# A change to a kernel

A Trainium2 kernel in raw Bass. Each change is traced through the code before it is run; then its result is given, and at the end why.

## The inputs

The reference program's inputs, by name, type and shape:

~~~text
x: float32 [16, 256, 320]
ctx_2048: float32 [16, 256, 512]
fside_S_0: float32 [256]
L0_xattn_Wq: float32 [320, 320]
L0_xattn_Wk: float32 [512, 320]
L0_xattn_Wv: float32 [512, 320]
L0_xattn_Wk_ip: float32 [512, 320]
L0_xattn_Wv_ip: float32 [512, 320]
L0_xattn_Wout: float32 [320, 320]
L0_xattn_bout: float32 [320]
L1_xattn_W_q: float32 [320, 320]
L1_xattn_W_k: float32 [512, 320]
L1_xattn_W_v: float32 [512, 320]
L1_xattn_W_k_ip: float32 [512, 320]
L1_xattn_W_v_ip: float32 [512, 320]
L1_xattn_W_out: float32 [320, 320]
L1_xattn_b_out: float32 [320]
~~~

## The kernel

This version passes the check below. Parts that the changes do not touch are left out, as marked.

~~~python
from contextlib import ExitStack
import concourse.bass as bass
from concourse import mybir
F32 = mybir.dt.float32
F32R = mybir.dt.float32r
I32 = mybir.dt.int32
ALU = mybir.AluOpType
ACT = mybir.ActivationFunctionType
AX = mybir.AxisListType
B, S, C, CD, H, D = 16, 256, 320, 512, 20, 16
T = 256
HG = 4
NGRP = H // HG
SLOT = 32
CK, CC = 112, (0, 112, 208)
TWICE = 3 * CK - C
CO, TWICE_O = (0, 112, 209), 3 * CK - C - 1
MT = [(0, 112), (112, 112), (224, 96)]
OF_GROUP = ((0,), (0, 1), (1,), (1, 2), (2,))
KC = CD // 128
Q_PARTS = (0, 1, 0)
K_PARTS = (0, 0, 1)
KQ, KM = 65, 65
STACKS = 2 * len(Q_PARTS)
LEAD, ROWS = 11, 2
SCALE = float(D) ** -0.5
EPS = 1e-12
ROOT_STEPS, ROOT_SEED = 12, float(0x5f3759df)
NP = 8
S1, G1 = B * H, B * NGRP
T0, T1 = -2 * H, 2 * S1 + 4 * H
NT0, NI0, NV0, TRK0 = 77, T - 77, D + 1, KM + 4
NT, NI, NV, TRK1 = T - 4, 4, D + 6, KM + 2
N2 = NT - 128
NIP = B * NI
NS, NZ = 4, 6
AT0 = dict(q=(-9, -5, -1), k=(-8, -4, 0), spill=(-7, -3, 1), x_in=-22, xts=-14, c_in=-15, cts=-1, tl=2, norm=3, g0=3, tpt=4,
           sem=6, v=(10, 14, 18), xb_in=53, num=44, hst=49, htl=50, om=(63, 66), y=(64, 67), yt=(72, 73), out=69, out_t=74)
AT1 = dict(q=(0, 4, 9), k=(1, 5, 10), spill=(2, 6, 11), x_in=-22, xts=-9, c_in=-15, ctn=-4, cts=-2, v=(6, 8), gr=(12, 13), gl=(13, 14),
           vip_in=38, vip=46, cmb=48, rs=((48, 49, 50, 51, 52, 53), (48, 49, 50, 51, 52, 53)), inv=56, f0=60, f2=61, sub=64, tx=65, sum=68, f1=71,
           ptt=72, hst=(74, 76), htl=(75, 77), om=(78, 82), y=(79, 83), out=84, xb_in=66)
OWN0 = {0: dict(q=(-9, -9, -9), cts=1), B - 3: dict(om=(62, 66), y=(63, 67), out=68, yt=(74, 75), out_t=76),
         B - 2: dict(om=(62, 63), y=(63, 64), out=65, yt=(74, 76), out_t=77),
         B - 1: dict(hst=54, htl=55, om=(62, 74), y=(63, 75), out=76, yt=(76, 78), out_t=79, xb_in=58)}
LATE1 = {B - 3: dict(om=(77, 79), y=(78, 80), out=81),
         B - 2: dict(cmb=46, rs=((46, 47, 48, 49, 50, 51), (46, 47, 48, 49, 50, 51)), inv=52, f0=53, f2=54, sub=55, tx=56, sum=57, f1=58, ptt=59,
                     hst=(60, 62), htl=(61, 63), om=(66, 68), y=(67, 69), out=70, xb_in=62),
         B - 1: dict(cmb=46, rs=((46, 47, 48, 49, 50, 51), (46, 47, 48, 49, 50, 51)), inv=52, f0=52, f2=53, sub=53, tx=53, sum=54, f1=54, ptt=55,
                     hst=(57, 58), htl=(58, 59), om=(59, 60), y=(60, 61), out=(60, 61), xb_in=35)}
NORM, ONCE, VALL_OUT = -9, -17, -6
ROOTS = tuple(range(2 * H, 2 * H + 32, 4))
FILL0, WV0, WO0 = 4 - H, (3 - H, 4 - H), 6
WQ_IN, WQ_HI, WQ_LO = S1 - 39, S1 - 35, S1 - 34
WK_IN, WK_HI, WK_LO = S1 - 38, S1 - 33, S1 - 32
WV_IN, WV_HI, WV_LO = S1 - 28, S1 - 24, S1 - 23
WO_IN, WO_HI, WO_LO = S1 + 35, S1 + 41, (S1 + 43, S1 + 46, S1 + 49)
MASKS_IN, SMALL = S1 - 21, S1 - 19
ONES_OF = (S1 - 18, S1 + 2)
def of0(t, off):
    b, r = divmod(t - off, H)
    return b + 1 if r == 0 and 0 <= b + 1 < B else None
def of1(t, off):
    return of0(t - S1, off)
def at0(t, name, *at):
    for b in range(B):
        off = OWN0.get(b, AT0).get(name, AT0[name])
        for n in at:
            off = off[n]
        if t == off + H * (b - 1):
            return b
    return None
def slot1(b, name, *at):
    off = LATE1.get(b, AT1).get(name, AT1[name])
    for n in at:
        off = off[n]
    return off
def at1(t, name, *at):
    for b in range(B):
        if t - S1 == slot1(b, name, *at) + H * (b - 1):
            return b
    return None
def both(t, off0, off1):
    return fore(of0(t, off0), of1(t, off1))
def fore(b0, b1):
    return [b for b in (b0, None if b1 is None else B + b1) if b is not None]
def due_group(t, off, lo=0, hi=2 * G1):
    g, r = divmod(t - off, HG)
    return g if r == 0 and lo <= g < hi else None
def stacked(b):
    return 16 * STACKS * b + (16 if b > B else 0)
def mrows(g):
    return 16 * (g // 2 + 1)
class Ring:
    def __init__(self, banks):
        self.banks, self.freed, self.until, self.bank = banks, [None] * len(banks), [T0] * len(banks), {}
    def take(self, key, freed, until, among):
        n = min(range(among), key=lambda i: self.until[i])
        free, self.freed[n], self.until[n] = self.freed[n], freed, until
        self.bank[key] = self.banks[n]
        return self.bank[key], free
def product(e, out, pairs):
    for n, (lhs, rhs) in enumerate(pairs):
        ins = e.matmul(out, lhs, rhs, start=(n == 0), stop=(n == len(pairs) - 1))
    return ins
def product3(e, out, lhs, rhs, cut_l, cut_r, chunks):
    return product(e, out, [(cut_l(lhs[i], c), cut_r(rhs[j], c)) for c in range(chunks) for i, j in ((0, 0), (1, 0), (0, 1))])
def semaphores(nc, ctx, names):
    return {n: ctx.enter_context(nc.semaphore("s_" + n)) for n in names.split()}
def whole(w_dr):
    return w_dr.rearrange("(k p) n -> p k n", p=128)
def build(nc, ctx, a, parts_h, sel_h, rows_h, vall, x1, x1_t, out):
    def tiles(stack):
        def sb(name, shape, dt=F32):
            return stack.enter_context(nc.sbuf_tensor(name, shape, dt))
        def pair(name, shape):
            return sb(name + "H", shape, F32R), sb(name + "L", shape, F32R)
        return sb, pair
    with ExitStack() as raw:
        sb, _ = tiles(raw)
        WQR, WKR, WVR, WOR = ([sb(f"{n}R{i}", [128, k, C]) for i in range(2)] for n, k in (("WQ", 3), ("WK", KC), ("WV", KC), ("WO", 3)))
    sb, pair = tiles(ctx)
    WQ, WK, WV, WO = pair("WQ", [128, 3, C]), pair("WK", [128, KC, C]), pair("WV", [128, KC, C]), pair("WO", [128, 3, C])
    IDENT, MASK, HALF = sb("IDENT", [128, 128]), sb("MASK", [128, 2]), sb("HALF", [128, NIP])
    XT, XTS = sb("XT", [128, 3, S]), pair("XTS", [128, 3, S])
    CT, CTS = sb("CT", [128, KC, T]), pair("CTS", [128, KC, T])
    QKF, PARTS = sb("QKF", [128, 3, 2 * S]), sb("PARTS", [128, 3, 2, 2 * S], F32R)
    QS, KS = sb("QS", [TRK0, H, S], F32R), sb("KS", [TRK0, H, T], F32R)
    MX, MN, NH = sb("MX", [128, 2, 2, 2 * HG]), sb("MN", [128, 2, 2, 4 * HG], F32R), sb("NH", [128, 2, 8 * HG])
    P, PVS = sb("P", [128, NP, 2 * S]), sb("PVS", [128, 2 * S])
    HS, HT, XB = sb("HS", [128, 2, C + 1]), pair("HT", [128, 3, S]), sb("XB", [128, 2, C])
    VB = sb("VB", [128, 2, 2, H, SLOT])
    KIP, RN = sb("KIP", [128, 3, NIP]), sb("RN", [128, 2, NIP])
    ZS = [sb(f"ZS{k}", [128, S]) for k in range(3)]
    with ExitStack() as first:
        sb, pair = tiles(first)
        with ExitStack() as raw:
            WVIR = [raw.enter_context(nc.sbuf_tensor(f"WVIR{i}", [128, KC, C], F32)) for i in range(2)]
        WVI = pair("WVI", [128, KC, C])
        VA, TA, ST = sb("VA", [NT0, 2, H, SLOT]), sb("TA", [128, 2, 2 * S]), sb("ST", [128, 2, 2 * S])
        SN, TMP = sb("SN", [128, 2, 2, NI0]), sb("TMP", [128, 2, 2, NI0])
        G0, TP, TPT, TPM = sb("G0", [NT0, T]), sb("TP", [128, 2, NT0]), sb("TPT", [NT0, S]), sb("TPM", [128, 4, 2])
# ... lines 142 to 144 left out
        YT = sb("YT", [128, 3, S])
    with ExitStack() as second:
        sb, pair = tiles(second)
        PH = sb("PH", [128, NS, 2 * S], F32R)
# ... lines 149 to 151 left out
        SC, RZ = sb("SC", [128, 3, 2, 80]), sb("RZ", [128, 2, H])
        sb("in_va", [128, 118])
        VIP = sb("VIP", [80, 2, C + 1])
        PM, ZP = sb("PM", [128, 2, 2 * S]), sb("ZP", [128, 2, 2 * S])
        GH, GL = sb("GH", [128, 2, 3, 128], F32R), sb("GL", [128, 2, 3, 128], F32R)
# ... lines 157 to 159 left out
        PT, FM = sb("PT", [80, S]), sb("FM", [128, 3, 2, H])
    ZS += [PVS[:, S:2 * S]]
    def bank(name):
        return ctx.enter_context(nc.psum_tensor(name, [128, 512], F32))
    NAT = [bank(f"NAT{k}") for k in range(2)]
    TR = [bank(f"TR{k}") for k in range(2)]
    PV = bank("PV")
    ring = Ring([bank(f"MISC{k}") for k in range(2)] + [bank("GP")])
    def gp_bank(s):
        return (NAT + [ring.banks[2]])[max(s - S1 + LEAD, -1) % 3]
    def take(key, freed, t, slots=None):
        return ring.take(key, freed, t + (slots or (1.3 if t < S1 else 0.8)), 3 if t < S1 - 2 else 2)
    flat = P[:, :, :].rearrange("p r n -> p (r n)")
    ki_raw, vi_raw = (flat[:, n:n + KC * C].rearrange("p (k n) -> p k n", n=C) for n in (0, KC * C))
    CIP, SQ = (flat[:, n:n + KC * NIP].rearrange("p (k n) -> p k n", n=NIP) for n in (2 * KC * C, 2 * KC * C + KC * NIP))
    ONES, VALL = flat[:, 3072:3200], flat[0:NIP, 3200:3200 + C]
    q = semaphores(nc, ctx, "w_q w_k w_v w_o w_rest sel x_in c_in xn_in spilled0 spilled1 spilled2 stack0 stack1 stack2 stack3 stack4 "
                   "mrow0 mrow1 mxw0 mxw1 store store_t fill clear clear_q w_hi w_lo xt_hi xt_lo ct_hi ct_lo qk qk_f qk_hi qk_lo "
                   "tl tpm texp tp tpt tpts g0 g0s snm sn stm st vm v nat mx nh nm tr sum exp pv pvs ont on "
                   "rec num hs hst ht_hi ht_lo om y yt yts w_cip w_ip once once_s once_q norm rn vall_out "
                   "sel_h clear1 w1_q w1_k w1_v w1_o w1_m w1_hi w1_lo ready pads vfix gr vc gh gl ctn vip_in vip sc tail ph pm gp zp zs "
                   "cmb xl_in g0z fill0 nrm fu fexp tx ptt pt")
    FILLS = 6
    block = ctx.enter_context(nc.Block())
    XL = XT[:, :, :].rearrange("p c s -> p (c s)")[:, 0:2 * C].rearrange("p (a c) -> p a c", c=C)
    def of_v(b):
        return 3 * min(b, B) + 2 * max(b - B, 0)
    def heads_of(b):
        return ON1[:, b % 2, :, :].rearrange("p a (h s) -> p a h s", s=NV)
    def tr_free(e, s):
        if s >= 2:
            e.wait_ge(q["sum"] if s - 2 < S1 else q["exp"], s - 1)
    def root_step(e, b, n):
        z, y, w = NRM[:, 0, :, :], NRM[:, 1, :, :], NRM[:, 2, :, :]
        if n == 0:
            if b == 0:
                e.wait_ge(q["hs"], B)
                e.wait_ge(q["pv"], G1)
            e.wait_ge(q["on"], G1 + NGRP * (b + 1))
            e.tensor_scalar(z, heads_of(b)[:, :, :, D + 5], 1e-30, None, ALU.max).then_inc(q["nrm"], 1)
            return
# ... lines 201 to 203 left out
        elif n == 2:
            e.tensor_scalar(y.bitcast(I32), w.bitcast(I32), -1.0, ROOT_SEED, ALU.mult, ALU.add).then_inc(q["nrm"], 1)
        elif n % 3 == 0:
            e.tensor_tensor(w, y, z, ALU.mult).then_inc(q["nrm"], 1)
        elif n % 3 == 1:
            e.scalar_tensor_tensor(w, w, -0.5, y, ALU.mult, ALU.mult).then_inc(q["nrm"], 1)
        else:
            e.scalar_tensor_tensor(y, w, 1.5, y, ALU.add, ALU.mult).then_inc(q["nrm"], 1)
    def parts_low(e, b, m):
        mn = MT[m][1]
        e.tensor_tensor(PARTS[0:mn, m, 1, :], QKF[0:mn, m, :], PARTS[0:mn, m, 0, :].bitcast(F32), ALU.subtract).then_inc(q["qk_lo"], 1)
    @block.tensor
    def _(e):
        for t in range(T0, T1):
            for off, lo, hi, width in ((HG + 4, 0, G1, 4), (HG + 5, G1, 2 * G1, 2)):
                g = due_group(t, off, lo, hi)
                if g is not None:
                    k, free = take(("on", g), (q["on"], g + 1), t, 0.5)
                    e.wait_ge(*free)
                    e.wait_ge(q["pvs"], g + 1)
# ... lines 224 to 227 left out
            if b is not None:
                for i in range(2):
# ... lines 230 to 233 left out
                    for c, c0 in enumerate(CO):
                        ins = e.transpose(k[0:CK, c * 128:(c + 1) * 128], HS[:, i, c0:c0 + CK], IDENT[:, :])
                    ins.then_inc(q["hst"], 1)
            b = of0(t, AT0["sem"])
            if b is not None:
# ... lines 239 to 446 left out
            for n, off in enumerate(AT1["v"]):
                b = of1(t, off)
                if b is not None:
# ... lines 450 to 452 left out
                    if b == 0 and n == 0:
                        e.wait_ge(q["w1_lo"], 3)
                    product3(e, k[0:w_n, 0:C], CTS, WV, lambda x, c: x[:, c, t0:t0 + w_n], lambda y, c: y[:, c, :], KC).then_inc(q["vm"], 1)
            for n, off in enumerate(AT1["gr"]):
                b = of1(t, off)
                if b is not None:
                    k, free = take(("gr", b, n), (q["gl"], 3 * b + (2, 3)[n]), t, 1.4)
                    e.wait_ge(*free)
                    if n == 0:
                        product3(e, k[:, 0:T], CTS, CTS, lambda x, c: x[:, c, 0:128], lambda y, c: y[:, c, :], KC).then_inc(q["gr"], 1)
                    else:
                        product3(e, k[0:N2, 0:128], CTS, CTS, lambda x, c: x[:, c, 128:NT], lambda y, c: y[:, c, 128:T], KC).then_inc(q["gr"], 1)
            if t == NORM:
                k, free = take("rnm", (q["rn"], 1), t)
                e.wait_ge(*free)
                e.wait_ge(q["once_q"], 1)
                e.wait_ge(q["fill"], FILLS)
                product(e, k[:, 0:NIP], [(ONES, SQ[:, c, :]) for c in range(KC)]).then_inc(q["norm"], 1)
            if t == ONCE:
                k, free = take("kip", (q["once_s"], 2), t)
                e.wait_ge(*free)
                e.wait_ge(q["w_ip"], 32)
                for m, (m0, mn) in enumerate(MT):
                    ins = product(e, k[0:mn, m * NIP:(m + 1) * NIP], [(ki_raw[:, c, m0:m0 + mn], CIP[:, c, :]) for c in range(KC)])
                ins.then_inc(q["once"], 1)
                k, free = take("vall", (q["once_s"], 3), t)
                e.wait_ge(*free)
                product(e, k[0:NIP, 0:C], [(CIP[:, c, :], vi_raw[:, c, :]) for c in range(KC)]).then_inc(q["once"], 1)
    @block.scalar
    def _(e):
# ... lines 483 to 488 left out
        for t in range(T0, T1):
            s = t + LEAD - 1 - S1
            if 0 <= s < S1:
                b, h = divmod(s, H)
                if s == 0:
                    e.wait_ge(q["pv"], G1 - NGRP)
                if h == 0 and b >= 3:
                    e.wait_ge(q["fu"], 8 * (b - 3) + 2)
                e.wait_ge(q["mx"], S1 + s + 1)
                e.mul(SC[:, b % 3, :, NI * h:NI * h + NI], NAT[s % 2][:, :].rearrange("p (a t) -> p a t", a=2)[:, :, NT:T], SCALE).then_inc(q["sc"], 1)
            g = due_group(t, HG + 4, 0, G1)
            if g is not None:
# ... lines 501 to 504 left out
                e.copy(ON0[:, b % 2, :, :, :].rearrange("p v a (h s) -> p (v a) h s", s=NV0)[:, :, HG * hg:HG * hg + HG, :],
                       ring.bank["on", g][:, :].rearrange("p (v h s) -> p v h s", v=4, s=SLOT)[:, :, :, 0:NV0]).then_inc(q["on"], 1)
            g = due_group(t, HG + 5, G1)
            if g is not None:
# ... lines 509 to 524 left out
            b = of0(t, AT0["sem"])
            if b is not None:
# ... lines 527 to 531 left out
                e.wait_ge(q["stm"], b + 1)
                e.copy(ST[:, b % 2, :], ring.bank["st", b][:, :]).then_inc(q["st"], 1)
            s = t
            if 0 <= s < 2 * S1:
# ... lines 536 to 544 left out
                else:
                    e.wait_ge(q["tr"], s + 1)
                    e.activation(P[:, s % NP, :], TR[s % 2][:, :], ACT.Exp, scale=SCALE).then_inc(q["exp"], 1)
                    if s - S1 >= NS:
                        e.wait_ge(q["gp"], s - S1 - NS + 1)
                        e.wait_ge(q["pm"], s - S1 - NS + 1)
                    e.wait_ge(q["exp"], s + 1)
                    e.copy(PH[:, s % NS, :], P[:, s % NP, :]).then_inc(q["ph"], 1)
            for off, lo, hi, width in ((HG + 1, 0, G1, 2 * S), (HG + 3, G1, 2 * G1, S)):
                g = due_group(t, off, lo, hi)
# ... lines 555 to 557 left out
                    e.wait_ge(q["pv"], g + 1)
                    e.copy(PVS[:, 0:width], PV[:, 0:width]).then_inc(q["pvs"], 1)
            for m in range(3):
                for b in both(t, AT0["k"][m], AT1["k"][m]):
                    mn, k, w = MT[m][1], ring.bank["qk", b, m], S + T if b < B else S + NT
                    if b and m == 0:
                        e.wait_ge(q["qk_lo"], 3 * b)
                        if b <= B:
                            e.wait_ge(q["tl"], b)
                        if b == B:
                            e.wait_ge(q["once_s"], 2)
                    if b:
                        e.wait_ge(q[f"spilled{m}"], 32 * b)
                    e.wait_ge(q["qk"], 3 * b + m + 1)
                    if b < B:
                        e.copy(QKF[0:mn, m, 0:w], k[0:mn, 0:w]).then_inc(q["qk_f"], 1)
                        e.copy(PARTS[0:mn, m, 0, 0:w], k[0:mn, 0:w]).then_inc(q["qk_hi"], 1)
                    else:
                        ip = KIP[0:mn, m, NI * (b - B):NI * (b - B) + NI]
                        e.copy(QKF[0:mn, m, w:S + T], ip)
                        e.copy(QKF[0:mn, m, 0:w], k[0:mn, 0:w])
                        e.copy(PARTS[0:mn, m, 0, w:S + T], ip)
                        e.copy(PARTS[0:mn, m, 0, 0:w], k[0:mn, 0:w]).then_inc(q["qk_hi"], 1)
            b = at1(t, "sub")
            if b is not None:
                if b:
                    e.wait_ge(q["fu"], 8 * b)
                e.wait_ge(q["fu"], 8 * b + 4)
                e.activation(FU[:, 4, :, :], FU[:, 3, :, :], ACT.Exp).then_inc(q["fexp"], 1)
            b = at1(t, "ptt")
            if b is not None:
                if b == 0:
                    e.wait_ge(q["store_t"], 48 * B)
                else:
                    e.wait_ge(q["hst"], 2 * (B + b))
                e.wait_ge(q["ptt"], b + 1)
                e.copy(PT[:, :], ring.bank["ptt", b][0:80, 0:S]).then_inc(q["pt"], 1)
            for i in range(2):
                b = at1(t, "hst", i)
                if b is not None:
                    b += B
                    if b:
                        e.wait_ge(q["om"], 2 * (b - 1) + i + 1)
                    e.wait_ge(q["hst"], 2 * b + i + 1)
                    e.copy(HT[0][0:CK, :, i * 128:(i + 1) * 128],
                           ring.bank["hst", b, i][0:CK, 0:384].rearrange("p (c q) -> p c q", c=3)).then_inc(q["ht_hi"], 1)
            for i in range(2):
                b = at0(t, "yt", i)
                if b is not None:
                    if b and i == 0:
                        e.wait_ge(q["store_t"], 48 * b)
                    e.wait_ge(q["yt"], 2 * b + i + 1)
                    e.copy(YT[0:CK, :, i * 128:(i + 1) * 128],
                           ring.bank["yt", b, i][0:CK, 0:384].rearrange("p (c q) -> p c q", c=3)).then_inc(q["yts"], 1)
            for c in range(3):
                for b in both(t, AT0["xts"] + c, AT1["xts"] + c):
# ... lines 614 to 665 left out
            for n, off in enumerate(AT1["v"]):
                b = of1(t, off)
                if b is not None:
                    w_n = (128, N2)[n]
                    if n == 0:
                        if b < 2:
                            e.wait_ge(q["vfix"], 3 * (b + 1))
                        else:
                            e.wait_ge(q["pv"], G1 + NGRP * (b - 1))
                    e.wait_ge(q["vm"], of_v(B + b) + n + 1)
                    e.copy(VB[0:w_n, b % 2, n, :, 0:D], ring.bank["v", B + b, n][0:w_n, 0:C].rearrange("p (h d) -> p h d", d=D)).then_inc(q["v"], 1)
            for n, off in enumerate(AT1["gr"]):
                b = of1(t, off)
                if b is not None:
                    k, p = ring.bank["gr", b, n], b % 2
                    w_n, c0 = ((128, NT), (N2, N2))[n]
                    if n == 0:
                        if b == 0:
                            e.wait_ge(q["pads"], 4)
                        if b >= 2:
                            e.wait_ge(q["gp"], H * (b - 1))
                    e.wait_ge(q["gr"], 2 * b + n + 1)
                    e.copy(VB[0:w_n, p, n, :, D + 1:D + 5], k[0:w_n, c0:c0 + 4].unsqueeze(1).broadcast_to([w_n, H, 4])).then_inc(q["vc"], 1)
                    if n == 0:
                        e.copy(GH[:, p, 0, :], k[:, 0:128]).then_inc(q["gh"], 1)
                        e.mul(GH[:, p, 1, 0:N2], k[:, 128:NT], 2.0).then_inc(q["gh"], 1)
                    else:
                        e.copy(GH[0:N2, p, 2, 0:N2], k[0:N2, 0:N2]).then_inc(q["gh"], 1)
            if t == WV0[0]:
                e.wait_ge(q["w_v"], 32)
                e.copy(WV[0][:, :, :], WVR[1][:, :, :]).then_inc(q["w_hi"], 1)
            if t == WV0[1]:
                e.copy(WVI[0][:, :, :], WVIR[1][:, :, :]).then_inc(q["w_hi"], 1)
            if t == WO0:
                e.wait_ge(q["clear"], 2)
                e.wait_ge(q["w_o"], 64)
                e.copy(WO[0][0:CK, :, :], WOR[1][0:CK, :, :]).then_inc(q["w_hi"], 1)
            if t == ONCE:
                e.wait_ge(q["once"], 1)
                k = ring.bank["kip"]
                e.copy(KIP[0:112, 0:2, :], k[0:112, 0:2 * NIP].rearrange("p (m n) -> p m n", m=2)).then_inc(q["once_s"], 1)
                e.copy(KIP[0:96, 2, :], k[0:96, 2 * NIP:3 * NIP]).then_inc(q["once_s"], 1)
                e.wait_ge(q["once"], 2)
                e.copy(VALL, ring.bank["vall"][0:NIP, 0:C]).then_inc(q["once_s"], 1)
            if t == WQ_HI:
                e.wait_ge(q["w1_q"], 48)
                e.wait_ge(q["clear1"], 1)
                e.copy(WQ[0][0:CK, :, :], WQR[1][0:CK, :, :]).then_inc(q["w1_hi"], 1)
            if t == WK_HI:
                e.wait_ge(q["w1_k"], 16)
                e.copy(WK[0][:, :, :], WKR[1][:, :, :]).then_inc(q["w1_hi"], 1)
            if t == WV_HI:
                e.wait_ge(q["w1_v"], 16)
                e.copy(WV[0][:, :, :], WVR[1][:, :, :]).then_inc(q["w1_hi"], 1)
            if t == WO_HI:
                e.wait_ge(q["w1_o"], 64)
                e.wait_ge(q["clear1"], 2)
                e.copy(WO[0][0:CK, :, :], WOR[1][0:CK, :, :]).then_inc(q["w1_hi"], 1)
    @block.vector
    def _(e):
        e.memset(WQR[1][0:TWICE, 2, :], 0.0).then_inc(q["clear"], 1)
        e.memset(WOR[1][0:TWICE_O, 2, :], 0.0).then_inc(q["clear"], 1)
        e.wait_ge(q["w_hi"], 1)
        e.tensor_tensor(WQ[1][0:CK, :, :], WQR[1][0:CK, :, :], WQ[0][0:CK, :, :].bitcast(F32), ALU.subtract).then_inc(q["w_lo"], 1)
        for c in range(3):
            e.wait_ge(q["xt_hi"], c + 1)
            e.tensor_tensor(XTS[1][0:CK, c, :], XT[0:CK, c, :], XTS[0][0:CK, c, :].bitcast(F32), ALU.subtract).then_inc(q["xt_lo"], 1)
        e.memset(G0[:, :], 0.0).then_inc(q["g0z"], 1)
        e.memset(KS[0:KQ, :, :].bitcast(F32), 0.0).then_inc(q["clear"], 1)
        for t in range(T0, T1):
# ... lines 736 to 747 left out
                        e.tensor_tensor(GL[:, p, 0, :], k[:, 0:128], GH[:, p, 0, :].bitcast(F32), ALU.subtract).then_inc(q["gl"], 1)
# ... lines 749 to 751 left out
                        e.tensor_tensor(GL[0:N2, p, 2, 0:N2], k[0:N2, 0:N2], GH[0:N2, p, 2, 0:N2].bitcast(F32), ALU.subtract).then_inc(q["gl"], 1)
# ... lines 753 to 769 left out
                    e.tensor_tensor(x[:, i, :], ring.bank["om", b, i][:, 0:C], x[:, i, :], ALU.add).then_inc(q["y"], 1)
# ... lines 771 to 824 left out
            F = [FU[:, k, :, :].rearrange("p a (h n) -> p a h n", n=4) for k in range(5)]
# ... lines 826 to 894 left out
                e.tensor_tensor(ZP[:, s % 2, :], gp_bank(s)[:, :], PM[:, s % 2, :], ALU.mult).then_inc(q["zp"], 1)
# ... lines 896 to 907 left out
            if b is not None:
                if b:
                    e.wait_ge(q["hs"], b)
                e.wait_ge(q["on"], NGRP * (b + 1))
                for v in range(2):
                    e.reciprocal(R1[:, v, :, :], ON0[:, b % 2, v, :, :].rearrange("p a (h s) -> p a h s", s=NV0)[:, :, :, D]).then_inc(q["rec"], 1)
# ... lines 914 to 932 left out
            if t == FILL0:
                e.wait_ge(q["fill0"], 2)
                e.memset(VA[:, :, :, D:D + 1], 1.0).then_inc(q["fill"], 1)
                e.wait_ge(q["w_rest"], 3 * 16)
                e.tensor_copy(VB[:, :, 0, :, D], IPONE[:, :].unsqueeze(1).broadcast_to([128, 2, H])).then_inc(q["fill"], 1)
                e.memset(VB[:, :, 1, :, D:D + 1], 1.0).then_inc(q["fill"], 1)
                e.memset(HS[:, :, C:C + 1], 1.0).then_inc(q["fill"], 1)
                e.memset(ONES, 1.0).then_inc(q["fill"], 1)
                e.memset(HALF[:, :], 0.5).then_inc(q["fill"], 1)
            if t == WV0[0]:
                e.wait_ge(q["w_hi"], 2)
                e.tensor_tensor(WV[1][:, :, :], WVR[1][:, :, :], WV[0][:, :, :].bitcast(F32), ALU.subtract).then_inc(q["w_lo"], 1)
            if t == WV0[1]:
                e.wait_ge(q["w_hi"], 3)
                e.tensor_tensor(WVI[1][:, :, :], WVIR[1][:, :, :], WVI[0][:, :, :].bitcast(F32), ALU.subtract).then_inc(q["w_lo"], 1)
            if t == WO0:
                e.wait_ge(q["w_hi"], 4)
                e.tensor_tensor(WO[1][0:CK, :, :], WOR[1][0:CK, :, :], WO[0][0:CK, :, :].bitcast(F32), ALU.subtract).then_inc(q["w_lo"], 1)
            if t == NORM:
                e.wait_ge(q["norm"], 1)
                e.tensor_copy(RN[:, 0, :], ring.bank["rnm"][:, 0:NIP]).then_inc(q["rn"], 1)
            if t == ROOTS[-1] + 4:
                e.wait_ge(q["once_q"], 1 + len(ROOTS))
                e.tensor_scalar(RN[:, 0, :], RN[:, 1, :], EPS, 2.0, ALU.max, ALU.mult).then_inc(q["rn"], 1)
                e.wait_ge(q["rn"], 2)
                e.reciprocal(RN[:, 1, :], RN[:, 0, :]).then_inc(q["rn"], 1)
            for p, slot in enumerate(ONES_OF):
                if t == slot:
                    e.wait_ge(q["pv"], G1 - NGRP + NGRP * p)
                    e.memset(VB[:, p, 0, :, D:D + 1], 1.0).then_inc(q["vfix"], 1)
                    e.memset(VB[96:128, p, 1, :, 0:D + 1], 0.0).then_inc(q["vfix"], 1)
                    e.wait_ge(q["vfix"], 3 * p + 2)
                    e.memset(VB[96:N2, p, 1, :, D:D + 1], 1.0).then_inc(q["vfix"], 1)
            if t == S1 - LEAD + 1:
                e.wait_ge(q["stm"], B)
                e.wait_ge(q["sn"], B)
                for x in (GH, GL):
                    e.memset(x[:, :, 1, N2:128].bitcast(F32), 0.0).then_inc(q["pads"], 1)
                    e.memset(x[:, :, 2, N2:128].bitcast(F32), 0.0).then_inc(q["pads"], 1)
    @block.gpsimd
    def _(e):
# ... lines 974 to 976 left out
        for t in range(T0, T1):
# ... lines 978 to 986 left out
                e.tensor_tensor(ZS[s % NZ][:, :], ZP[:, s % 2, 0:S], ZP[:, s % 2, S:2 * S], ALU.add).then_inc(q["zs"], 1)
# ... lines 988 to 998 left out
                    e.tensor_tensor(x, x, R1[:, v, :, :].unsqueeze(3).broadcast_to([128, 2, H, D]), ALU.mult).then_inc(q["num"], 1)
# ... lines 1000 to 1025 left out
                e.tensor_tensor(VIP[:, b % 2, 0:C], VIP[:, b % 2, 0:C], VMASK[:, :], ALU.mult).then_inc(q["vip"], 1)
# ... lines 1027 to 1042 left out
                e.tensor_tensor(WQ[1][0:CK, :, :], WQR[1][0:CK, :, :], WQ[0][0:CK, :, :].bitcast(F32), ALU.subtract).then_inc(q["w1_lo"], 1)
            if t == WK_LO:
                e.wait_ge(q["w1_hi"], 2)
                e.tensor_tensor(WK[1][:, :, :], WKR[1][:, :, :], WK[0][:, :, :].bitcast(F32), ALU.subtract).then_inc(q["w1_lo"], 1)
            if t == WV_LO:
                e.wait_ge(q["w1_hi"], 3)
                e.tensor_tensor(WV[1][:, :, :], WVR[1][:, :, :], WV[0][:, :, :].bitcast(F32), ALU.subtract).then_inc(q["w1_lo"], 1)
            for c, slot in enumerate(WO_LO):
                if t == slot:
                    e.wait_ge(q["w1_hi"], 4)
                    e.tensor_tensor(WO[1][0:CK, c, :], WOR[1][0:CK, c, :], WO[0][0:CK, c, :].bitcast(F32), ALU.subtract).then_inc(q["w1_lo"], 1)
            if t == SMALL:
                e.wait_ge(q["vm"], 3 * B)
                e.memset(E21[:, :], 0.0).then_inc(q["ready"], 1)
                e.wait_ge(q["ready"], 1)
                e.memset(E21[:, 21:22], 1.0).then_inc(q["ready"], 1)
            if t == S1 + 3:
                e.wait_ge(q["pv"], G1)
                e.memset(VIP[:, :, C:C + 1], 0.0).then_inc(q["ready"], 1)
    @block.sync
    def _(e):
        def load_x(b):
            for c, c0 in enumerate(CC):
                src = a["x_t"][b, c0:c0 + CK, :] if b < B else x1_t[b - B, c0:c0 + CK, :]
                e.dma_start(XT[0:CK, c, :], src).then_inc(q["x_in"], 16)
        def load_ctx(b):
            e.dma_start(CT[:, :, :], a["ctx_t"][b % B].rearrange("(k q) t -> q k t", q=128)).then_inc(q["c_in"], 16)
        def load_rows(dst, w, sem):
            for c, c0 in enumerate(CC):
                e.dma_start(dst[TWICE * (c // 2):CK, c, :], w[c0 + TWICE * (c // 2):c0 + CK, :]).then_inc(sem, 16)
        def load_out(dst, w, bias, sem):
            for c, c0 in enumerate(CC):
                e.dma_start(dst[TWICE_O * (c // 2):CK - c // 2, c, :], w[c0 + TWICE * (c // 2):c0 + CK, :]).then_inc(sem, 16)
            e.dma_start(dst[CK - 1:CK, 2, :], bias).then_inc(sem, 16)
        def spill(b, m):
            m0, mn = MT[m]
            e.wait_ge(q["qk_lo"], 3 * b + m + 1)
            for i in range(2):
                e.dma_start(parts_h[b % 2, i, :, m0:m0 + mn, :].rearrange("j r t -> r j t"),
                            PARTS[0:mn, m, :, i * S:(i + 1) * S].bitcast(F32)).then_inc(q[f"spilled{m}"], 16)
        def stack(b, hg):
            h0, h1 = HG * hg, HG * hg + HG
            for r in range(len(Q_PARTS)):
                for i, dst, parts in ((0, QS, Q_PARTS), (1, KS, K_PARTS)):
                    e.dma_start(dst[16 * r:16 * r + 16, h0:h1, :].bitcast(F32),
                                parts_h[b % 2, i, parts[r], D * h0:D * h1, :].rearrange("(h d) t -> d h t", d=D)).then_inc(q[f"stack{hg}"], 16)
        load_rows(WQR[1], a["L0_xattn_Wq"], q["w_q"])
        load_x(0)
        load_ctx(0)
# ... lines 1092 to 1095 left out
        e.dma_start(IPONE[:, :], a["ip_rows"]).then_inc(q["w_rest"], 16)
        e.dma_start(sel_h[0:4, :], a["sel0"]).then_inc(q["sel_h"], 16)
        e.dma_start(sel_h[4:6, :], a["sel1"]).then_inc(q["sel_h"], 16)
        e.dma_start(WVR[1][:, :, :], whole(a["L0_xattn_Wv"])).then_inc(q["w_v"], 16)
        e.dma_start(WVIR[1][:, :, :], whole(a["L0_xattn_Wv_ip"])).then_inc(q["w_v"], 16)
# ... lines 1101 to 1105 left out
        load_x(1)
        e.wait_ge(q["sel_h"], 32)
        e.dma_start(KS[KM:TRK0, :, :].bitcast(F32), sel_h[0:4, :].unsqueeze(1).broadcast_to([4, H, T])).then_inc(q["sel"], 16)
        e.wait_ge(q["clear"], 3)
        e.wait_ge(q["clear_q"], 1)
        for t in range(T0, T1):
            g = due_group(t, HG - LEAD + 2)
            if g is not None:
                if g >= 2:
                    e.wait_ge(q[f"mrow{g % 2}"], mrows(g - 2))
                e.wait_ge(q["nm"], g + 1)
                e.dma_start(rows_h[g % 2].rearrange("c (k r) -> k c r", k=4), NH[:, g % 2, :]).then_inc(q[f"mxw{g % 2}"], 16)
            g = due_group(t, HG - LEAD + 2 + ROWS)
            if g is not None:
                hg, n = g % NGRP, 2 if g < G1 else 1
                e.wait_ge(q[f"mxw{g % 2}"], mrows(g))
                e.dma_start(QS[KM:KM + 2 * n, HG * hg:HG * hg + HG, :].bitcast(F32),
                            rows_h[g % 2].rearrange("(part grp c) q -> part grp (c q)", part=2, grp=2)[:, 0:n, :]
                            .rearrange("part grp q -> (part grp) q") if n == 2 else
                            rows_h[g % 2].rearrange("(part grp c) q -> part grp (c q)", part=2, grp=2)[:, 0, :]).then_inc(q[f"mrow{g % 2}"], 16)
            g = due_group(t, -4 * HG)
            if g is not None:
                b, hg = divmod(g, NGRP)
                for m in OF_GROUP[hg]:
                    e.wait_ge(q[f"spilled{m}"], 32 * (b + 1))
                if b:
                    e.wait_ge(q["tr"], HG * (g - NGRP) + HG)
                stack(b, hg)
                if b == B:
                    e.dma_start(KS[KM:TRK1, HG * hg:HG * hg + HG, :].bitcast(F32),
                                sel_h[4:6, :].unsqueeze(1).broadcast_to([2, HG, T])).then_inc(q[f"stack{hg}"], 16)
            for m in range(3):
                for b in both(t, AT0["spill"][m], AT1["spill"][m]):
                    if b >= 2:
                        for hg in (g for g in range(NGRP) if m in OF_GROUP[g]):
                            e.wait_ge(q[f"stack{hg}"], stacked(b - 1))
                    spill(b, m)
            if t == VALL_OUT:
                e.wait_ge(q["once_s"], 3)
                e.dma_start(vall, VALL).then_inc(q["vall_out"], 16)
            b = of1(t, AT1["vip_in"])
            if b is not None:
                if b < 2:
                    e.wait_ge(q["ready"], 3)
                if b:
                    e.wait_ge(q["vip"], b)
                if b >= 2:
                    e.wait_ge(q["hst"], 2 * (B + b - 1))
                e.dma_start(VIP[:, b % 2, 0:C], vall[NI * b:NI * b + NI, :].unsqueeze(0).broadcast_to([H, NI, C])).then_inc(q["vip_in"], 16)
            b = at0(t, "xb_in")
            if b is not None:
                if b:
                    e.wait_ge(q["store"], 16 * b)
                    e.wait_ge(q["yt"], 2 * b)
                e.dma_start(XB[:, :, :], a["x"][b].rearrange("(a q) c -> q a c", q=128)).then_inc(q["xn_in"], 16)
            b = at1(t, "xb_in")
            if b == B - 1:
                e.wait_ge(q["xt_lo"], 3 * 2 * B)
                e.dma_start(XL, x1[b].rearrange("(a q) c -> q a c", q=128)).then_inc(q["xl_in"], 16)
            elif b is not None:
                e.wait_ge(q["store"], 16 * (B + b))
                if b == 0:
                    e.wait_ge(q["yt"], 2 * B)
                e.dma_start(XB[:, :, :], x1[b].rearrange("(a q) c -> q a c", q=128)).then_inc(q["xn_in"], 16)
            b = at0(t, "out")
            if b is not None:
                e.wait_ge(q["y"], 2 * b + 2)
                e.dma_start(x1[b].rearrange("(a q) c -> q a c", q=128), XB[:, :, :]).then_inc(q["store"], 16)
            for i in range(2):
                if t - S1 == slot1(B - 1, "out", i) + H * (B - 2):
# ... lines 1176 to 1191 left out
            if b is not None:
                e.wait_ge(q["xt_lo"], 3 * (B + b))
                e.wait_ge(q["store_t"], 48 * min(b + (12 if b < 4 else 11), B))
                load_x(B + b)
            b = of0(t, AT0["c_in"])
# ... lines 1197 to 1209 left out
            if t == WK_IN:
                e.dma_start(WKR[1][:, :, :], whole(a["L1_xattn_W_k"])).then_inc(q["w1_k"], 16)
            if t == WV_IN:
                e.wait_ge(q["vm"], 3 * B - 2)
                e.dma_start(WVR[1][:, :, :], whole(a["L1_xattn_W_v"])).then_inc(q["w1_v"], 16)
            if t == MASKS_IN:
                e.wait_ge(q["vm"], 3 * B)
                e.dma_start(VMASK[:, :], a["vmask"]).then_inc(q["w1_m"], 16)
            if t == WO_IN:
                e.wait_ge(q["om"], 2 * B)
                load_out(WOR[1], a["L1_xattn_W_out"], a["bias1"], q["w1_o"])
        e.wait_ge(q["store"], 32 * B + 16)
        e.wait_ge(q["store_t"], 48 * B)
        for hg in range(NGRP):
            e.wait_ge(q[f"stack{hg}"], stacked(2 * B))
def program(nc, a, out):
    x1 = nc.dram_tensor("x1", (B, S, C), F32, kind="Internal").ap()
    x1_t = nc.dram_tensor("x1_t", (B, C, S), F32, kind="Internal").ap()
    parts = nc.dram_tensor("qk_parts", (2, 2, 2, C, S), F32, kind="Internal").ap()
    sel = nc.dram_tensor("row_sel", (6, T), F32, kind="Internal").ap()
    rows = nc.dram_tensor("max_rows", (2, 32, 128), F32, kind="Internal").ap()
    vall = nc.dram_tensor("v_ip", (B * 4, C), F32, kind="Internal").ap()
    with ExitStack() as ctx:
        build(nc, ctx, a, parts, sel, rows, vall, x1, x1_t, out)
def kernel(**inputs):
    import numpy as np
    import concourse.bacc as _bacc
    from concourse.bass_utils import run_bass_kernel_spmd as _run
    arr = {k: np.ascontiguousarray(v) for k, v in inputs.items()}
    ctx2048 = arr.pop("ctx_2048")
    arr["x_t"] = np.ascontiguousarray(arr["x"].transpose(0, 2, 1))
    arr["ctx_t"] = np.ascontiguousarray(ctx2048.transpose(0, 2, 1))
    arr["ctx_ip_t"] = np.ascontiguousarray(ctx2048[:, -4:, :].transpose(2, 0, 1).reshape(CD, B * 4))
    arr["bias0"] = np.ascontiguousarray(arr.pop("L0_xattn_bout").reshape(1, C))
    arr["bias1"] = np.ascontiguousarray(arr.pop("L1_xattn_b_out").reshape(1, C))
    arr["ident"] = np.eye(128, dtype=np.float32)
    for n, nt in ((0, 77), (1, T - 4)):
        s = np.zeros((2, 2 - n, T), np.float32)
        s[:, 0, :nt] = 1
        if n == 0:
            s[:, 1, nt:] = 1
        arr[f"sel{n}"] = s.reshape(-1, T)
    arr["ip_rows"] = np.repeat((np.arange(128) >= 77).astype(np.float32)[:, None], H, axis=1)
    arr["mask"] = np.ascontiguousarray(arr.pop("fside_S_0").reshape(2, 128).T)
    arr["vmask"] = (np.arange(80)[:, None] // 4 == np.arange(C)[None, :] // D).astype(np.float32)
    nc = _bacc.Bacc("TRN2", target_bir_lowering=False, num_devices=1)
    arrays, args = {}, {}
    for name, v in arr.items():
        arrays[f"in_{name}"] = v
        args[name] = nc.dram_tensor(f"in_{name}", v.shape, mybir.dt.from_np(v.dtype), kind="ExternalInput").ap()
    out = nc.dram_tensor("out_0", (B, S, C), F32, kind="ExternalOutput").ap()
    program(nc, args, out)
    r = _run(nc, [arrays], core_ids=[0])
    return r.results[0]["out_0"]
~~~

## The check

Each version is built for the chip and then run in the instruction-level simulator with its race detector on. The run must end, and the outputs must be finite and agree with the reference within bounds. A version can fail by a data race, a semaphore race, a deadlock, NaN or inf, wrong values, a read of memory that it has not written, or a refusal by the build. The simulator fills memory that was never written with NaN and refuses most reads of bytes that still belong to an earlier tile.

## Change 1, to the kernel above

~~~diff
--- before.py
+++ after.py
@@ -35,7 +35,7 @@
 NIP = B * NI
 NS, NZ = 4, 6
 AT0 = dict(q=(-9, -5, -1), k=(-8, -4, 0), spill=(-7, -3, 1), x_in=-22, xts=-14, c_in=-15, cts=-1, tl=2, norm=3, g0=3, tpt=4,
-           sem=6, v=(10, 14, 18), xb_in=53, num=44, hst=49, htl=50, om=(63, 66), y=(64, 67), yt=(72, 73), out=69, out_t=74)
+           sem=6, v=(10, 14, 18), xb_in=53, num=44, hst=49, htl=50, om=(64, 67), y=(65, 68), yt=(72, 73), out=69, out_t=74)
 AT1 = dict(q=(0, 4, 9), k=(1, 5, 10), spill=(2, 6, 11), x_in=-22, xts=-9, c_in=-15, ctn=-4, cts=-2, v=(6, 8), gr=(12, 13), gl=(13, 14),
            vip_in=38, vip=46, cmb=48, rs=((48, 49, 50, 51, 52, 53), (48, 49, 50, 51, 52, 53)), inv=56, f0=60, f2=61, sub=64, tx=65, sum=68, f1=71,
            ptt=72, hst=(74, 76), htl=(75, 77), om=(78, 82), y=(79, 83), out=84, xb_in=66)
@@ -108,7 +108,7 @@
     return {n: ctx.enter_context(nc.semaphore("s_" + n)) for n in names.split()}
 def whole(w_dr):
     return w_dr.rearrange("(k p) n -> p k n", p=128)
-def build(nc, ctx, a, parts_h, sel_h, rows_h, vall, x1, x1_t, out):
+def build(nc, ctx, a, parts_h, kip_h, sel_h, rows_h, vall, x1, x1_t, out):
     def tiles(stack):
         def sb(name, shape, dt=F32):
             return stack.enter_context(nc.sbuf_tensor(name, shape, dt))
@@ -129,7 +129,7 @@
     P, PVS = sb("P", [128, NP, 2 * S]), sb("PVS", [128, 2 * S])
     HS, HT, XB = sb("HS", [128, 2, C + 1]), pair("HT", [128, 3, S]), sb("XB", [128, 2, C])
     VB = sb("VB", [128, 2, 2, H, SLOT])
-    KIP, RN = sb("KIP", [128, 3, NIP]), sb("RN", [128, 2, NIP])
+    KIP, RN = sb("KIP", [128, 3, 2, NIP], F32R), sb("RN", [128, 2, NIP])
     ZS = [sb(f"ZS{k}", [128, S]) for k in range(3)]
     with ExitStack() as first:
         sb, pair = tiles(first)
@@ -177,7 +177,7 @@
                    "mrow0 mrow1 mxw0 mxw1 store store_t fill clear clear_q w_hi w_lo xt_hi xt_lo ct_hi ct_lo qk qk_f qk_hi qk_lo "
                    "tl tpm texp tp tpt tpts g0 g0s snm sn stm st vm v nat mx nh nm tr sum exp pv pvs ont on "
                    "rec num hs hst ht_hi ht_lo om y yt yts w_cip w_ip once once_s once_q norm rn vall_out "
-                   "sel_h clear1 w1_q w1_k w1_v w1_o w1_m w1_hi w1_lo ready pads vfix gr vc gh gl ctn vip_in vip sc tail ph pm gp zp zs "
+                   "sel_h clear1 w1_q w1_k w1_v w1_o w1_m w1_hi w1_lo ready pads vfix gr kip_lo kip_out ip_cols vc gh gl ctn vip_in vip sc tail ph pm gp zp zs "
                    "cmb xl_in g0z fill0 nrm fu fexp tx ptt pt")
     FILLS = 6
     block = ctx.enter_context(nc.Block())
@@ -210,8 +210,8 @@
         else:
             e.scalar_tensor_tensor(y, w, 1.5, y, ALU.add, ALU.mult).then_inc(q["nrm"], 1)
     def parts_low(e, b, m):
-        mn = MT[m][1]
-        e.tensor_tensor(PARTS[0:mn, m, 1, :], QKF[0:mn, m, :], PARTS[0:mn, m, 0, :].bitcast(F32), ALU.subtract).then_inc(q["qk_lo"], 1)
+        mn, w = MT[m][1], S + T if b < B else S + NT
+        e.tensor_tensor(PARTS[0:mn, m, 1, 0:w], QKF[0:mn, m, 0:w], PARTS[0:mn, m, 0, 0:w].bitcast(F32), ALU.subtract).then_inc(q["qk_lo"], 1)
     @block.tensor
     def _(e):
         for t in range(T0, T1):
@@ -469,7 +469,7 @@
                 e.wait_ge(q["fill"], FILLS)
                 product(e, k[:, 0:NIP], [(ONES, SQ[:, c, :]) for c in range(KC)]).then_inc(q["norm"], 1)
             if t == ONCE:
-                k, free = take("kip", (q["once_s"], 2), t)
+                k, free = take("kip", (q["kip_lo"], 2), t)
                 e.wait_ge(*free)
                 e.wait_ge(q["w_ip"], 32)
                 for m, (m0, mn) in enumerate(MT):
@@ -564,8 +564,6 @@
                         e.wait_ge(q["qk_lo"], 3 * b)
                         if b <= B:
                             e.wait_ge(q["tl"], b)
-                        if b == B:
-                            e.wait_ge(q["once_s"], 2)
                     if b:
                         e.wait_ge(q[f"spilled{m}"], 32 * b)
                     e.wait_ge(q["qk"], 3 * b + m + 1)
@@ -573,10 +571,7 @@
                         e.copy(QKF[0:mn, m, 0:w], k[0:mn, 0:w]).then_inc(q["qk_f"], 1)
                         e.copy(PARTS[0:mn, m, 0, 0:w], k[0:mn, 0:w]).then_inc(q["qk_hi"], 1)
                     else:
-                        ip = KIP[0:mn, m, NI * (b - B):NI * (b - B) + NI]
-                        e.copy(QKF[0:mn, m, w:S + T], ip)
                         e.copy(QKF[0:mn, m, 0:w], k[0:mn, 0:w])
-                        e.copy(PARTS[0:mn, m, 0, w:S + T], ip)
                         e.copy(PARTS[0:mn, m, 0, 0:w], k[0:mn, 0:w]).then_inc(q["qk_hi"], 1)
             b = at1(t, "sub")
             if b is not None:
@@ -703,8 +698,8 @@
             if t == ONCE:
                 e.wait_ge(q["once"], 1)
                 k = ring.bank["kip"]
-                e.copy(KIP[0:112, 0:2, :], k[0:112, 0:2 * NIP].rearrange("p (m n) -> p m n", m=2)).then_inc(q["once_s"], 1)
-                e.copy(KIP[0:96, 2, :], k[0:96, 2 * NIP:3 * NIP]).then_inc(q["once_s"], 1)
+                e.copy(KIP[0:112, 0:2, 0, :], k[0:112, 0:2 * NIP].rearrange("p (m n) -> p m n", m=2)).then_inc(q["once_s"], 1)
+                e.copy(KIP[0:96, 2, 0, :], k[0:96, 2 * NIP:3 * NIP]).then_inc(q["once_s"], 1)
                 e.wait_ge(q["once"], 2)
                 e.copy(VALL, ring.bank["vall"][0:NIP, 0:C]).then_inc(q["once_s"], 1)
             if t == WQ_HI:
@@ -939,6 +934,14 @@
                 e.memset(HS[:, :, C:C + 1], 1.0).then_inc(q["fill"], 1)
                 e.memset(ONES, 1.0).then_inc(q["fill"], 1)
                 e.memset(HALF[:, :], 0.5).then_inc(q["fill"], 1)
+            if t == ONCE:
+                k = ring.bank["kip"]
+                e.wait_ge(q["once_s"], 1)
+                e.tensor_tensor(KIP[0:112, 0:2, 1, :], k[0:112, 0:2 * NIP].rearrange("p (m n) -> p m n", m=2),
+                                KIP[0:112, 0:2, 0, :].bitcast(F32), ALU.subtract).then_inc(q["kip_lo"], 1)
+                e.wait_ge(q["once_s"], 2)
+                e.tensor_tensor(KIP[0:96, 2, 1, :], k[0:96, 2 * NIP:3 * NIP], KIP[0:96, 2, 0, :].bitcast(F32),
+                                ALU.subtract).then_inc(q["kip_lo"], 1)
             if t == WV0[0]:
                 e.wait_ge(q["w_hi"], 2)
                 e.tensor_tensor(WV[1][:, :, :], WVR[1][:, :, :], WV[0][:, :, :].bitcast(F32), ALU.subtract).then_inc(q["w_lo"], 1)
@@ -1078,8 +1081,9 @@
             m0, mn = MT[m]
             e.wait_ge(q["qk_lo"], 3 * b + m + 1)
             for i in range(2):
-                e.dma_start(parts_h[b % 2, i, :, m0:m0 + mn, :].rearrange("j r t -> r j t"),
-                            PARTS[0:mn, m, :, i * S:(i + 1) * S].bitcast(F32)).then_inc(q[f"spilled{m}"], 16)
+                n = NT if i and b >= B else S
+                e.dma_start(parts_h[b % 2, i, :, m0:m0 + mn, 0:n].rearrange("j r t -> r j t"),
+                            PARTS[0:mn, m, :, i * S:i * S + n].bitcast(F32)).then_inc(q[f"spilled{m}"], 16)
         def stack(b, hg):
             h0, h1 = HG * hg, HG * hg + HG
             for r in range(len(Q_PARTS)):
@@ -1130,10 +1134,19 @@
                     e.wait_ge(q[f"spilled{m}"], 32 * (b + 1))
                 if b:
                     e.wait_ge(q["tr"], HG * (g - NGRP) + HG)
+                if b >= B:
+                    e.wait_ge(q["ip_cols"], 16 * (b - B + 1))
                 stack(b, hg)
                 if b == B:
                     e.dma_start(KS[KM:TRK1, HG * hg:HG * hg + HG, :].bitcast(F32),
                                 sel_h[4:6, :].unsqueeze(1).broadcast_to([2, HG, T])).then_inc(q[f"stack{hg}"], 16)
+            b = of1(t, AT1["spill"][0])
+            if b is not None:
+                if b == 0:
+                    e.wait_ge(q["kip_out"], 48)
+                for hg in range(NGRP):
+                    e.wait_ge(q[f"stack{hg}"], stacked(B + b - 1))
+                e.dma_start(parts_h[b % 2, 1, :, :, NT:T], kip_h[:, :, NI * b:NI * b + NI]).then_inc(q["ip_cols"], 16)
             for m in range(3):
                 for b in both(t, AT0["spill"][m], AT1["spill"][m]):
                     if b >= 2:
@@ -1141,6 +1154,9 @@
                             e.wait_ge(q[f"stack{hg}"], stacked(b - 1))
                     spill(b, m)
             if t == VALL_OUT:
+                e.wait_ge(q["kip_lo"], 2)
+                for m, (m0, mn) in enumerate(MT):
+                    e.dma_start(kip_h[:, m0:m0 + mn, :].rearrange("j r n -> r j n"), KIP[0:mn, m, :, :].bitcast(F32)).then_inc(q["kip_out"], 16)
                 e.wait_ge(q["once_s"], 3)
                 e.dma_start(vall, VALL).then_inc(q["vall_out"], 16)
             b = of1(t, AT1["vip_in"])
@@ -1226,11 +1242,12 @@
     x1 = nc.dram_tensor("x1", (B, S, C), F32, kind="Internal").ap()
     x1_t = nc.dram_tensor("x1_t", (B, C, S), F32, kind="Internal").ap()
     parts = nc.dram_tensor("qk_parts", (2, 2, 2, C, S), F32, kind="Internal").ap()
+    kip = nc.dram_tensor("k_ip", (2, C, B * 4), F32, kind="Internal").ap()
     sel = nc.dram_tensor("row_sel", (6, T), F32, kind="Internal").ap()
     rows = nc.dram_tensor("max_rows", (2, 32, 128), F32, kind="Internal").ap()
     vall = nc.dram_tensor("v_ip", (B * 4, C), F32, kind="Internal").ap()
     with ExitStack() as ctx:
-        build(nc, ctx, a, parts, sel, rows, vall, x1, x1_t, out)
+        build(nc, ctx, a, parts, kip, sel, rows, vall, x1, x1_t, out)
 def kernel(**inputs):
     import numpy as np
     import concourse.bacc as _bacc
~~~

### Trace

1. Hunks in order.
 - `AT0` om (63,66)→(64,67) and y (64,67)→(65,68).
 - `build` gains `kip_h`.
 - `KIP` becomes [128,3,2,64] F32R.
 - Semaphores `kip_lo`, `kip_out`, `ip_cols` are added.
 - `parts_low` narrows to width w.
 - The "kip" bank is freed by `kip_lo` 2.
 - Scalar loses the `once_s` 2 wait at b == B and the two `ip` copies.
 - Scalar `KIP` copies go to part 0.
 - Vector gains the low part at `ONCE`.
 - `spill` writes NT columns for layer-1 K.
 - `stack` waits on `ip_cols`. A new DMA fills columns NT:T.
 - `kip_h` is written at `VALL_OUT`. `program` declares `k_ip`.

2. Schedule shift. B=16, H=20, S1=320. Default batches now have om at 64 and 67 and y at 65 and 68. Batches B-3 to B-1 keep their own om/y. Sync `out` stays at 69 and waits `y >= 2b+2`. The second y sits at 68, so this wait is fed by an earlier slot. `yt` at 72 is later still.

3. Does the shift break the PSUM ring? om now falls at residue 4 mod 20, where `tpt` also sits and an "on" take happens every fourth t. It leaves residue 3, where g0 sits. `Ring.take` makes each user wait on the bank's previous release, so a collision costs time. A hang would need that release to lie behind something tensor issues later. The y release sits one slot after om, the same distance as before. The om take lines and the tpt lines are left out, so no full cycle check is possible. Nothing printed forms a cycle.

4. `KIP` size and aliasing. It grows from 768 to 1536 bytes per partition. Printed persistent tiles sum in bytes:
 - weights 35840; IDENT, MASK and HALF 776; XT/XTS/CT/CTS 21504;
 - QKF and PARTS 18432; QS and KS 40960; MX/MN/NH 640;
 - P and PVS 18432; HS/HT/XB 11272; VB 10240; KIP/RN/ZS 5120.

 That is 163216. The printed `first` tiles (WVI 10240, VA 5120, TA and ST 8192, SN and TMP 5728, G0/TP/TPT/TPM 2696, YT 3072) add 35048, for 198264. The Trainium skill's SBUF page gives about 208 KiB, leaving about 14,600 bytes for lines 142 to 144. Those must hold ON0, R1 and perhaps more. ON0's view implies 2·2·2·20·17·4 = 10880, so about 3.7 KB is left. The total cannot be closed, but the estimate fits.

5. Do the overlays between stacks move apart? `first` and `second` both begin after KIP, RN and ZS, so both shift by 768. The in-place raw weights lie before KIP, and WVIR/WVI shift together. Relative placement is unchanged.

6. New vector block, t = -17. Tensor writes "kip" columns 0:192 and increments `once` to 1. Scalar copies rows 0:112 of columns 0:128 (`once_s` 1), then rows 0:96 of columns 128:192 (`once_s` 2). Vector's first subtract waits 1 and its second waits 2. Each reads the part-0 bytes after their producer. One PSUM input and one SBUF input are legal for vector, and shapes are [112,2,64] and [96,64]. Output F32R with a bitcast input matches the other low parts.

7. Do scalar and vector meet in one bank? After `once_s` 1, vector reads bank "kip" while scalar may still read it for its second copy. Both only read. No bytes change, so this is not a byte race. The Trainium skill's PSUM page however says that a ScalarE read against a VectorE read in one bank and quadrant raises a collision on silicon. That is a real hazard, and no wait stands between the two. Whether the simulator's detector reports read against read is not shown; the check describes a data race as two accesses that nothing orders, bank conflicts among them. The doubt stays open.

8. Release of that bank. The next taker waits `kip_lo` 2. That value follows the second subtract, which waited for `once_s` 2, so both engines have finished reading. Both subtracts are on vector, whose queue is FIFO. The "vall" take at the same t either uses another bank or waits for this value.

9. Can vector's wait at -17 hang? Scalar at -17 runs `WV0[0]` (needs `w_v` DMAs) before `ONCE`. Vector's `WV0[0]` wait for `w_hi` 2 comes after its new block. Scalar's printed `ONCE` part needs only tensor. Tensor's "vall" release may need `kip_lo`, which needs only `once_s` 2, issued by scalar before its wait for `once` 2. No cycle.

10. Removed block. The `once_s` wait guarded the `KIP` reads that are also removed. Layer 1 now leaves QKF and PARTS columns 508:512 with old contents. `parts_low` uses w = 508, and `spill` reads S : S+252 = 256:508. No printed reader touches the last four.

11. `kip_h`. At t = -6 sync waits `kip_lo` 2, which implies part 0 as well. Three DMAs cover rows 0:112, 112:224 and 224:320, reading [mn,2,64], all written. `kip_out` reaches 48, the full sum, and the b == 0 reader waits for 48. Later readers follow on the same sync program.

12. `ip_cols` slot. `of1(t, 2)` gives b=0 at 302, b=1 at 322, b=15 at 602. Stack for group 80 is at 304 and waits 16; group 85 is at 324 and waits 32; group 155 is at 604 and waits 256. Every DMA is issued before its stack. Source and destination are both [2,320,4]; parity b%2 equals (B+b)%2 since B=16.

13. Overwrite of parts still being stacked? The DMA waits on all five `stack` semaphores for `stacked(B+b-1)`, meaning batches through B+b-2, the last users of that parity. For b=0 it is 96·15 = 1440; for b=1, 1536; for b=2, 96·17+16 = 1648, counting the sel DMA of batch B.

14. Can increments of batch B+b-1, already issued, satisfy that wait early? Those stacks first waited for `tr` through the same group of the previous batch. Tensor must have consumed that batch's stack, so its DMAs were complete, provided tensor waits on the stack, which is in unprinted lines. `spill` already relies on the same chain. At b=1, group 84 is issued at 320, before 322, so even hg=4 is covered.

15. Do two `ip_cols` DMAs overlap on their semaphore? Between 302 and 322 the stack waits for 16, so each has landed before the next. The spill writes columns 0:252 and this DMA 252:256, which are disjoint. Together they give stack all 256 columns of both parts.

16. Values. The old path rounded `KIP` to a high part and subtracted from a full copy. The new one does the same from PSUM, so the two parts carry the same numbers.

17. Weighing. Data flow, counts and slots close. The riskiest new access is the `ip_cols` DMA into `parts_h`, closed by the waits on `stacked(B+b-1)` and by `e.wait_ge(q["ip_cols"], 16 * (b - B + 1))`. The remaining doubts are the read against read in bank "kip" (possible B), then ring pressure and space. A pass is the likelier forecast.

Verdict before the run: it passes the check (chance of passing: 66 in 100).

### Result

The version failed with a data race.

~~~text
PsumBankConflict: PSUM bank conflict (core 0): DVE READ(GP) and the earlier Activation READ(GP) both use PSUM bank 7, partitions 0-31, and nothing orders them: the earlier instruction is Activation instruction #17 and engine DVE is only synchronized with Activation instructions through #16.
Prior Instruction I-15542 : ACT TensorCopy out=[dt.float32r@KIP_set+256:[[384, 96], [1, 64]]] in=[dt.float32@GP_set+128:[[512, 96], [1, 64]]]  update:S[s_once_s]++1
Current Instruction I-21376 : DVE TensorTensor wait:S[s_once_s]>=1 out=[dt.float32r@KIP_set+64:[[384, 112], [128, 2], [1, 64]]] in=[dt.float32@GP_set:[[512, 112], [1, 128]], dt.float32@KIP_set:[[384, 112], [128, 2], [1, 64]]] op=AluOpType.subtract  update:S[s_kip_lo]++1
~~~

## Trying a fix

Step 7 found this. Bank GP is "kip"; Activation #17 is the second `KIP` copy, 96 rows, while DVE's 112-row subtract waits only `s_once_s` 1, ordered through #16. The repair must make that first subtract wait for 2, so both scalar reads precede either vector read.

~~~diff
--- before.py
+++ after.py
@@ -937,5 +937,5 @@
             if t == ONCE:
                 k = ring.bank["kip"]
-                e.wait_ge(q["once_s"], 1)
+                e.wait_ge(q["once_s"], 2)
                 e.tensor_tensor(KIP[0:112, 0:2, 1, :], k[0:112, 0:2 * NIP].rearrange("p (m n) -> p m n", m=2),
                                 KIP[0:112, 0:2, 0, :].bitcast(F32), ALU.subtract).then_inc(q["kip_lo"], 1)
~~~

At `once_s` 2 both scalar copies out of "kip" are complete, and `kip_lo` 2 still frees the bank after both subtracts. Scalar needs nothing from vector's new block to reach 2, so the printed lines give no cycle. No count or byte changes. The remaining risk is a fault that the early stop hid: the shifted om slots, or the `ip_cols` DMA against the stacks. The printed waits cover the latter, so a pass is likely. Chance of passing: 86 in 100.

The patched version passed the check.

The run confirms that waiting for `once_s` 2 orders both scalar reads before either vector read, and that no second fault lay behind the first under this check; the patched version was not run on a chip. The patch cures the fault. It gives up only the overlap of the first subtract with scalar's second copy, and keeps the whole change. The later wait for `once_s` 2 is now redundant. The try says of the `ip_cols` DMA that "The printed waits cover the latter", which is too much: as step 14 notes, the count for `stacked(B+b-1)` also rests on tensor's wait for each stack, in lines left out.

## Why change 1 failed

The deciding rule is in the message: two engines reading one PSUM bank on the same partitions need an order, though neither writes. The Trainium skill's page on PSUM agrees: it measured ScalarE read with VectorE read as `PSUM_COLLISION` on 20/20 executes, disjoint columns included, with mostly wrong data. A chip would be harmed whenever the reads overlap. Before the change only scalar's copies read the bank in the printed lines.

The trace in hindsight. Step 7 found the exact pair and left it open because "Whether the simulator's detector reports read against read is not shown". It also says that the check counts bank conflicts among data races; the check as printed names only "a data race" and does not spell that out. The PSUM page that the step cites does count reads against reads, and the step itself called the pair a real hazard. That was enough to forecast a data race as the likelier end.

Step 17 then weighed this certain missing order below the `ip_cols` DMA and ranked a pass first. It also called that DMA "closed" by the printed waits, although step 14 had left one condition to unprinted lines. Step 8 is right that the next taker is safe, but that protects the bank's release and not the two readers within it.

The slots, the `stacked` values 1440, 1536 and 1648, and the sums 163216 and 198264 recount correctly. The patched version's pass agrees with steps 12 to 15 on the `ip_cols` DMA.

To carry over. When a change gives a PSUM bank a second reading engine, check that each of its reads is ordered, in either direction, against every access of the other engine to that bank and quadrant, not merely against the access that produced its own operand; disjoint columns and read against read do not excuse the pair.
